# A change to a kernel

A Trainium2 kernel in Tile. Each change is traced through the code before it is run; then its result is given, and at the end why.

## The kernel

This version passes the check below. Parts that the changes do not touch are left out, as marked.

~~~python
import math
from contextlib import ExitStack
import concourse.bass as bass
import concourse.tile as tile
from concourse import mybir
from concourse.masks import make_identity
from concourse._compat import with_exitstack
F32 = mybir.dt.float32
BF16 = mybir.dt.bfloat16
I32 = mybir.dt.int32
U32 = mybir.dt.uint32
FP16 = mybir.dt.float16
# ... lines 13 to 18 left out
C = 256
KC = C // P
H0, D0, CF = 8, 32, 6
# ... lines 22 to 30 left out
def gnn_dense(
    ctx: ExitStack,
# ... lines 33 to 56 left out
):
# ... lines 58 to 66 left out
    ctx.enter_context(tc.manual_schedule())
    const = ctx.enter_context(tc.tile_pool(name="const", bufs=1))
    small = ctx.enter_context(tc.tile_pool(name="small", bufs=4))
    xpool = ctx.enter_context(tc.tile_pool(name="xpool", bufs=1))
    dram = ctx.enter_context(tc.tile_pool(name="scratch", bufs=1, space=DRAM))
# ... lines 72 to 83 left out
    def load_w(pool, src, name):
        w = pool.tile([P, KC, src.shape[1]], F32, name=name)
        nc.scalar.dma_start(w, src.rearrange("(k p) f -> p k f", p=P))
        return w
    def load(pool, src, name):
        t = pool.tile(list(src.shape), F32, name=name)
        nc.scalar.dma_start(t, src)
        return t
    def load_row(pool, src, n, name):
        t = pool.tile([n, src.shape[1]], F32, name=name)
        nc.scalar.dma_start(t, bcast_rows(src, n, src.shape[1]))
# ... lines 95 to 146 left out
        waiting = None
# ... lines 148 to 172 left out
        tiles, steps, nmax, den = {}, {}, {}, {}
# ... lines 174 to 205 left out
    with tc.tile_pool(name="l0", bufs=1) as l0:
# ... lines 207 to 255 left out
                ps = l0ps.tile([P, P], BF16, name="pt")
# ... lines 257 to 309 left out
        ) as ps_t, tc.tile_pool(name="l0_o", bufs=1, space=PSUM) as ps_o:
# ... lines 311 to 315 left out
                    a = l0w.tile([P, CH], I32, name="adj")
# ... lines 317 to 396 left out
    with tc.tile_pool(name="l1", bufs=1) as l1:
# ... lines 398 to 432 left out
        ) as ps_t, tc.tile_pool(
# ... lines 434 to 450 left out
    with tc.tile_pool(name="l2", bufs=1) as l2:
# ... lines 452 to 471 left out
        ) as ps_t, tc.tile_pool(
# ... lines 473 to 520 left out
    with tc.tile_pool(name="l3", bufs=1) as l3:
# ... lines 522 to 543 left out
        ) as ps_t, tc.tile_pool(name="l3_o", bufs=2, space=PSUM) as ps_o:
# ... lines 545 to 549 left out
                    now["mask"] = l3w.tile([P, N], BF16, name="mask")
                    nc.vector.tensor_scalar(now["mask"], e, 0.0, None, op0=OP.is_ge)
# ... lines 552 to 586 left out
RG = 4 * P
EC = 9
# ... lines 589 to 602 left out
def gnn_lists(
    ctx: ExitStack,
# ... lines 605 to 628 left out
):
# ... lines 630 to 634 left out
    NH = NB // HB
    SB = P // SEG
    KP = P
# ... lines 638 to 642 left out
    ctx.enter_context(tc.manual_schedule(engines={nc.tensor.engine}))
    const = ctx.enter_context(tc.tile_pool(name="const", bufs=1))
    small = ctx.enter_context(tc.tile_pool(name="small", bufs=4))
    dram = ctx.enter_context(tc.tile_pool(name="scratch", bufs=1, space=DRAM))
    nc.scalar.preload_act_table_set("natural_log_exp_and_others")
    def load(pool, src, name):
        t = pool.tile(list(src.shape), F32, name=name)
        nc.scalar.dma_start(t, src)
        return t
    def load_row(pool, src, n, name):
        t = pool.tile([n, src.shape[1]], F32, name=name)
        nc.scalar.dma_start(t, bcast_rows(src, n, src.shape[1]))
        return t
    def store(dst, src):
        nc.scalar.dma_start(dst, src)
    def store_two(dst, t, src):
        store(dst[(t - 1) * P : (t + 1) * P, :].rearrange("(i p) c -> p i c", p=P), src)
# ... lines 660 to 697 left out
    g_pool = ctx.enter_context(tc.tile_pool(name="g", bufs=G))
    rows12 = [const.tile([P, 2, ROW1], F32, name=f"row12_{i}") for i in range(2)]
    behind = {}
# ... lines 701 to 703 left out
    def centred(work, xt, mv):
# ... lines 705 to 708 left out
        behind["r"] = nc.vector.tensor_scalar(
# ... lines 710 to 722 left out
        pt = bank(ps, "pt")[:, :C].rearrange("p (k c) -> p k c", k=KC)
# ... lines 724 to 742 left out
    def fetch(pool, src, shape, name, dtype=F32, bufs=3):
        a = pool.tile(shape, dtype, name=name, bufs=bufs)
        nc.sync.dma_start(a, src)
# ... lines 746 to 794 left out
    ) as find, tc.tile_pool(name="work0", bufs=2) as work, tc.tile_pool(
# ... lines 796 to 798 left out
    ) as ps_t, tc.tile_pool(name="a_b", bufs=2, space=PSUM) as ps_b, tc.tile_pool(
        name="a_o", bufs=1, space=PSUM
    ) as ps_o:
# ... lines 802 to 815 left out
        same = keep.tile([P, SB], F32, name="same")
# ... lines 817 to 869 left out
        slot = keep.tile([P, KMAX + KX], F32, name="slot")
# ... lines 871 to 879 left out
        at = keep.tile([P, NT], F32, name="at")
# ... lines 881 to 964 left out
                    fill=0.0, base=base, channel_multiplier=step,
                )
        def later_weights():
            nc.scalar.dma_start(w1_s, w1.rearrange("(k p) f -> p k f", p=P))
            nc.scalar.dma_start(w2_s, w2_t.rearrange("(k p) f -> p k f", p=P))
            a1_s = load(keep, a1, "a1_s")
            a2_s = load(keep, a2, "a2_s")
            b1p_s = load(keep, b1_p, "b1p_s")
            ba_s = load_row(keep, ba1, P, "ba_s")
            nc.scalar.dma_start(bias1, bcast_rows(b1, P, C))
            nc.scalar.dma_start(wcat1[:, :, :C], w1_t.rearrange("(k p) f -> p k f", p=P))
            for row in rows12:
                nc.vector.memset(row[:, :, 0:1], 1.0)
            pairs = {}
            for name, a_s in (("1", a1_s), ("2", a2_s)):
                pairs[name] = keep.tile([P, KC, 2], F32, name=f"pair{name}")
                nc.vector.tensor_copy(pairs[name][:, :, 0], a_s[:, KC : 2 * KC])
                nc.vector.tensor_copy(pairs[name][:, :, 1], a_s[:, 0:KC])
            through(wcat1[:, :, C:], w1_s, lambda k: pairs["1"][:, k, :])
            through(wcat2, w2_s, lambda k: pairs["2"][:, k, :])
            a12 = keep.tile([P, KC], F32, name="a12")
            nc.vector.tensor_add(a12, a1_s[:, 0:KC], a1_s[:, KC : 2 * KC])
            nc.vector.tensor_copy(b1_rep, b1p_s[:, :, None].to_broadcast([P, KC, P]))
            ps = bank(ps_t, "pt")[:, :1]
            for k in range(KC):
                nc.tensor.matmul(
                    ps, lhsT=b1_rep[:, k, :], rhs=a12[:, k : k + 1], start=(k == 0), stop=(k == KC - 1)
                )
            nc.vector.tensor_add(cst, ps, ba_s)
        key_t, kps, masks = {}, {}, {}
        def on_dve(r, k):
            return r < 2 and k % 2 == 0
        def piece(r, k):
            a = find.tile([P, PB, RG], I32, name="adj", bufs=5)
            nc.sync.dma_start(a, adj_l[r, k].rearrange("p (b r) -> p b r", r=RG))
            m = masks[r, k] = find.tile([P, PB, RG], BF16, name="mask", bufs=4)
            if on_dve(r, k):
                nc.vector.tensor_scalar(m, a, 0.0, 0.5, op0=OP.is_gt, op1=OP.subtract)
            else:
                nc.scalar.activation(m, a, AF.Sign, bias=minus_half, scale=1.0)
            if k * PB // (RG // P) == r:
                d = bass.AP(
                    tensor=m.tensor, offset=m.offset + k * PB % (RG // P) * P,
                    ap=[m.ap[0], [RG + P, PB], [1, P]],
                )
                nc.vector.tensor_tensor(
                    d, d, off_diag[0 if on_dve(r, k) else 1][:, None, :].to_broadcast([P, PB, P]),
                    op=OP.min,
                )
        def pack(r, k):
            if k % 2 == 0:
                return
            for b in range((k - 1) * PB, (k + 1) * PB):
                h, at = divmod(b, HB)
                q, j = divmod(at, KP // CT)
                if at == 0:
                    kps[h] = bank(ps_k, "kps")
                    nc.tensor.matmul(kps[h][:KP, :RG], lhsT=lift_b, rhs=ones_b, start=True, stop=False)
                k_b, i = divmod(b, PB)
                nc.tensor.matmul(
                    kps[h][j * CT : (j + 1) * CT, :RG], lhsT=enc[0 if on_dve(r, k_b) else 1][:, q, :],
                    rhs=masks[r, k_b][:, i, :], start=False, stop=(at >= HB - KP // CT),
                )
            del masks[r, k - 1], masks[r, k]
            if (k + 1) * PB % HB == 0:
                h = k * PB // HB
                ps = kps.pop(h)[:KP, :RG]
                some = find.tile([P, RG], F32, name="some", bufs=1)
                nc.scalar.activation(some[:KP], ps, AF.Sign)
                key_t[r, h] = find.tile([P, RG], F32, name="key_t", bufs=2 * NH)
                nc.vector.scalar_tensor_tensor(
                    key_t[r, h][:KP], some[:KP], seg_of[:KP, h : h + 1], ps, op0=OP.mult, op1=OP.add
                )
        def rank(t):
            r, i = divmod(t, RG // P)
            src = bank(ps_t, "pt")[:, : NH * KP]
            for h in range(NH):
                nc.tensor.transpose(
                    src[:, h * KP : (h + 1) * KP], key_t[r, h][:KP, i * P : (i + 1) * P], ident[:KP, :KP]
                )
# ... lines 1045 to 1051 stand in the diff
        of0 = [{} for _ in range(NT)]
        rstd0 = {}
        def norm0(t):
            q, i = divmod(t, 4)
            if i == 0:
                rstd0[q] = (
                    find.tile([P, 4, 2], F32, name="mv0"), find.tile([P, 4], F32, name="rstd0", bufs=3)
                )
            mv, rstd = rstd0[q]
            xt = find.tile([P, C], F32, name="xt", bufs=4)
            nc.sync.dma_start(xt, tile_rows(x_in, t))
            of0[t]["r"] = centred(find, xt, mv[:, i, :])
            if i == 3:
                inverse(rstd, mv[:, :, 1])
        def turn0(t):
            of0[t]["hT"] = transposed(find, ps_t, of0[t].pop("r"))
        def rows0(t):
            rstd = rstd0[t // 4][1][:, t % 4 : t % 4 + 1]
            pp = times(ps_t, of0[t].pop("hT"), wcat0, C + 2 * H0)
            row = find.tile([P, ROW0], F32, name="row0", bufs=3)
            nc.scalar.activation(row[:, : C + H0], pp[:, : C + H0], AF.Copy, scale=rstd)
            nc.scalar.activation(own0[:, t, 0, :H0], pp[:, C + H0 :], AF.Copy, scale=rstd)
            nc.gpsimd.tensor_copy(row[:, C + H0 :], cv[:, t, :])
            store(tile_rows(table0, t), row)
            if t % 4 == 3:
                split(*(own0[:, t - 3 : t + 1, i] for i in range(3)))
        def decode(key, cols, rest):
            t, n = key.shape[1:]
            def tmp(name, dtype=I32):
                return find.tile([P, t * n], dtype, name=f"{name}{n}", tag=f"{name}{n}", bufs=1)
            k_i, seg, top_i, bits = tmp("k_i"), tmp("seg"), tmp("top"), tmp("bits", F32)
            left = tmp("left", F32)
            nc.vector.tensor_copy(k_i.rearrange("p (t k) -> p t k", k=n), key)
            nc.vector.tensor_scalar(
                seg, k_i, SEG, 4, op0=OP.logical_shift_right, op1=OP.logical_shift_left
            )
            nc.vector.tensor_scalar(bits.bitcast(I32), k_i, (1 << SEG) - 1, None, op0=OP.bitwise_and)
            nc.vector.tensor_copy(bits, bits.bitcast(I32))
            nc.vector.tensor_scalar(top_i, bits.bitcast(I32), 23, None, op0=OP.logical_shift_right)
            nc.vector.scalar_tensor_tensor(
                cols, seg.rearrange("p (t k) -> p t k", k=n), -126.0,
                top_i.rearrange("p (t k) -> p t k", k=n), op0=OP.add, op1=OP.add,
            )
            nc.vector.tensor_scalar(top_i, top_i, 23, None, op0=OP.logical_shift_left)
            nc.vector.tensor_sub(bits, bits, top_i.bitcast(F32))
            nc.vector.tensor_sub(
                left.rearrange("p (t k) -> p t k", k=n), key,
                top_i.bitcast(F32).rearrange("p (t k) -> p t k", k=n),
            )
            nc.vector.scalar_tensor_tensor(
                rest, bits.rearrange("p (t k) -> p t k", k=n), 0.0,
                left.rearrange("p (t k) -> p t k", k=n), op0=OP.is_gt, op1=OP.mult,
            )
        lists = {}
        def fails(s, value, bound, op=OP.is_gt):
            nc.vector.scalar_tensor_tensor(bad[:, s], value, bound, bad[:, s], op0=op, op1=OP.add)
        def columns(q, n):
            s = slice(q, q + n)
            K = KMAX + KX
            def tmp(name, *shape):
                return find.tile([P, GT, *shape], F32, name=name, bufs=1)[:, :n]
            cols, rest = tmp("cols", K), tmp("rest", KMAX)
            decode(keys[:, s, :], cols[:, :, :KMAX], rest)
            for i in range(n):
                nc.vector.max(out=more[:, q + i, :], in_=rest[:, i, :])
            more_i = find.tile([P, GT, 8], I32, name="more_i", bufs=1)[:, :n]
            bit_i = find.tile([P, GT, 8, SEG], I32, name="bit_i", bufs=1)[:, :n]
            other = tmp("other", 8, SEG)
            nc.vector.tensor_copy(more_i, more[:, s, :])
            nc.vector.tensor_tensor(
                bit_i, more_i[:, :, :, None].to_broadcast([P, n, 8, SEG]),
                powers[:, None, None, :].to_broadcast([P, n, 8, SEG]), op=OP.bitwise_and,
            )
            nc.vector.tensor_scalar(
                more_i, more_i, SEG, 4, op0=OP.logical_shift_right, op1=OP.logical_shift_left
            )
            nc.vector.tensor_tensor(
                other, more_i[:, :, :, None].to_broadcast([P, n, 8, SEG]),
                col_no[:, None, None, :].to_broadcast([P, n, 8, SEG]), op=OP.add,
            )
            nc.vector.scalar_tensor_tensor(
                other, bit_i, 0.0, other, op0=OP.is_gt, op1=OP.mult
            )
            for i in range(n):
                nc.vector.max(out=cols[:, i, KMAX:], in_=other[:, i].rearrange("p k s -> p (k s)"))
            fails(s, cols[:, :, K - 1], 0.0)
            is_ = find.tile([P, GT, 2, K], F32, name="is_", bufs=1)[:, :n]
            for i, bound in enumerate((0.0, float(NE))):
                nc.vector.tensor_scalar(is_[:, :, i, :], cols, bound, None, op0=OP.is_gt)
            all_, lasts = tmp("all_", 2), find.tile([P, GT, 2], F32, name="lasts")[:, :n]
            nc.vector.tensor_reduce(all_, is_, AX.X, OP.add)
            nc.vector.tensor_reduce(lasts, is_[:, :, :, :KMAX], AX.X, OP.add)
            nc.vector.tensor_sub(degree[:, s, 0], all_[:, :, 0], all_[:, :, 1])
            nc.any.tensor_copy(degree[:, s, 1], all_[:, :, 1])
            both = find.tile([P, GT, 2, K], FP16, name="both")[:, :n]
            nc.vector.tensor_scalar(
                both[:, :, 1, :], cols, float(-MID), FRACTION, op0=OP.add, op1=OP.mult
            )
            lists[q] = (is_, lasts, both)
        def places(q, n):
            s = slice(q, q + n)
            K = KMAX + KX
            is_, lasts, both = lists.pop(q)
            ps = bank(ps_t, "pt")[:, : 4 * n].rearrange("p (a t) -> p a t", a=4)
            nc.tensor.matmul(ps[:, 0, :], lhsT=below, rhs=degree[:, s, 0], start=True, stop=True)
            nc.tensor.matmul(ps[:, 1, :], lhsT=up_to, rhs=degree[:, s, 1], start=True, stop=True)
            for i in range(2):
                nc.tensor.matmul(ps[:, 2 + i, :], lhsT=ones, rhs=degree[:, s, i], start=True, stop=True)
            def tmp(name, *shape):
                return find.tile([P, GT, *shape], F32, name=name, bufs=1)[:, :n]
            end, first, step = tmp("end"), tmp("first", 2), tmp("step", 2)
            nc.vector.tensor_scalar(end, ps[:, 3, :], -1.0, float(HALF), op0=OP.mult, op1=OP.add)
            nc.vector.tensor_scalar(
                end, end, float(LATE * P - HALF), second, op0=OP.min, op1=OP.mult
            )
            nc.vector.scalar_tensor_tensor(
                at[:, s], ps[:, 0, :], room, end, op0=OP.add, op1=OP.add
            )
            nc.vector.tensor_scalar(at_late[:, s], ps[:, 1, :], float(HALF), None, op0=OP.add)
            nc.scalar.copy(of_tile[:, s, :], ps[:, 2:, :].rearrange("p a t -> p t a"))
            for i, a in enumerate((at, at_late)):
                nc.vector.scalar_tensor_tensor(
                    minus[:, s, i], a[:, s], -2.0, degree[:, s, i], op0=OP.mult, op1=OP.subtract
                )
            nc.vector.tensor_sub(first[:, :, 0], at[:, s], lasts[:, :, 1])
            nc.vector.tensor_sub(step[:, :, 0], at_late[:, s], first[:, :, 0])
            nc.vector.tensor_sub(step[:, :, 1], lasts[:, :, 0], degree[:, s, 1])
            nc.vector.tensor_add(first[:, :, 1], at[:, s], step[:, :, 1])
            nc.vector.tensor_sub(step[:, :, 1], at_late[:, s], first[:, :, 1])
            nc.vector.tensor_add(step[:, :, 1], step[:, :, 1], lasts[:, :, 1])
            place_, late = tmp("place_", K), is_[:, :, 1, :]
            for i, (a, b) in enumerate(((0, KMAX), (KMAX, K))):
                shape = [P, n, b - a]
                nc.vector.tensor_tensor(
                    late[:, :, a:b], late[:, :, a:b], step[:, :, i : i + 1].to_broadcast(shape),
                    op=OP.mult,
                )
                nc.vector.tensor_tensor(
                    place_[:, :, a:b], first[:, :, i : i + 1].to_broadcast(shape),
# ... lines 1191 to 1201 stand in the diff
                return find.tile([P, NT], F32, name=name, bufs=1)
            fails(every, keys[:, :, KMAX - 1], 0.0)
            fails(every, more[:, :, 7], 0.0)
            fails(every, at, from_, OP.is_lt)
            fails(every, at_late, floor, OP.is_lt)
            end, over, any_ = tmp("end_"), tmp("over"), tmp("any_")
            nc.vector.tensor_add(end, at, degree[:, :, 0])
            fails(every, end, to)
            fails(every, of_tile[:, :, 0], float(LATE * P))
            nc.vector.tensor_add(over, of_tile[:, :, 0], of_tile[:, :, 1])
            fails(every, over, float(EC * P))
            nc.vector.tensor_add(any_, degree[:, :, 0], degree[:, :, 1])
            nc.vector.tensor_add(any_, any_, loop)
            fails(every, any_, 0.5, OP.is_lt)
        def mark(t):
            st = of0[t]["st"] = find.tile([P, EC * P], BF16, name="st", bufs=7)
            marked(find, t, st)
        def find_edges(t):
            st, both = of0[t]["st"], of0[t].pop("list")
            K = KMAX + KX
            pe = bank(ps_t, "pt")[:, : EC * K].rearrange("p (c k) -> p c k", c=EC)
            nc.tensor.matmul(pe, lhsT=ident_b, rhs=edge, start=True, stop=False)
            for c in range(EC):
                for i in range(2):
                    nc.tensor.matmul(
                        pe[:, c, :], lhsT=st[:, c * P : (c + 1) * P], rhs=both[:, i, :],
                        start=False, stop=(c == EC - 1 and i == 1),
                    )
            near = find.tile([P, EC, K], F32, name="near", bufs=1)
            nc.scalar.activation(near, pe, AF.Abs, bias=half_less, scale=1.0)
            to_col = find.tile([P, EC], F32, name="to_col")
            nc.vector.tensor_reduce(to_col, near, AX.X, OP.min)
            nc.vector.scalar_tensor_tensor(
                to_col, to_col, 1.0 / FRACTION, last_col, op0=OP.mult, op1=OP.min
            )
            nc.vector.tensor_scalar(nbr[:, t, :], to_col, -1.0, 0.0, op0=OP.add, op1=OP.max)
        def begin0(t):
            of0[t]["x"] = fetch(work, tile_rows(x_in, t), [P, C], "x", bufs=4)
            of0[t]["g"] = gather_early(t, table0, ROW0, g_pool)
        def begin0_late(t):
            gather_late(t, of0[t]["g"], table0, ROW0)
        V0 = H0 + CF
        def before0(t):
            st = of0[t].pop("st")
            b = of0[t]["b"] = bank(ps_b, "pb")
            pe = b[:, : (EC + 1) * V0].rearrange("p (c k) -> p c k", c=EC + 1)
            for c in range(EC + 1):
                for i in range(3):
                    lhs = ident_b if c == SELF else st[:, c * P : (c + 1) * P]
                    nc.tensor.matmul(
                        pe[:, c, :], lhsT=lhs, rhs=upper(own0[:, t, i, :]), start=(i == 0),
                        stop=(i == 2 and c < SELF),
                    )
            nc.tensor.matmul(
                pe[:, SELF, :], lhsT=ident_b, rhs=noloop[:, t : t + 1].to_broadcast([P, V0]),
                start=False, stop=True,
            )
            s = of0[t]["s"] = work.tile([P, EC, P], F32, name="s_f")
            for a, b in ((0, 8), (8, EC)):
                pt = bank(ps_t, "pt", BF16)[:, : (b - a) * P].rearrange("p (c r) -> p c r", r=P)
                for c in range(a, b):
                    nc.tensor.transpose(pt[:, c - a, :], st[:, c * P : (c + 1) * P], ident_b)
                nc.scalar.copy(s[:, a:b, :], pt)
        def score0(t):
# ... lines 1266 to 1272 stand in the diff
        def turn_d(t):
            pd = of0[t]["b"][: EC * CF, 160 : 160 + P]
            nc.tensor.transpose(pd, of0[t].pop("d").rearrange("p c f -> p (c f)"), ident)
            d_t = of0[t]["d_t"] = work.tile([EC * CF, P], F32, name="d_t")
            nc.scalar.activation(d_t, pd, AF.Abs)
        def curve(t):
            pc = of0[t]["b"][:, 288 : 288 + EC * H0]
            nc.tensor.matmul(
                pc, lhsT=of0[t].pop("d_t"), rhs=wc_b.rearrange("p c h -> p (c h)"), start=True, stop=True
            )
        def weigh0(t):
            g, e, b = of0[t]["g"], of0[t].pop("e"), of0[t].pop("b")
            K = EC + 1
            pc = b[:, 288 : 288 + EC * H0].rearrange("p (c h) -> p c h", h=H0)
            nc.vector.tensor_add(e[:, :EC, :], e[:, :EC, :], pc)
            w = b[:, 400 : 400 + K * H0].rearrange("p (k h) -> p k h", h=H0)
            nc.scalar.activation(w, e, AF.Exp)
            nc.scalar.activation(g[:, :, C : C + H0], e, AF.Exp)
            gh = heads(g[:, :, :C], H0)
            nc.vector.tensor_mul(gh, gh, w[:, :, :, None].to_broadcast([P, K, H0, D0]))
        def attend0(t):
            g, s_f = of0[t].pop("g"), of0[t].pop("s")
            o = of0[t]["o"] = bank(ps_o, "o")[:, : C + H0]
            summed(o, s_f, g, C + H0, [(ident, g[:, SELF, : C + H0])])
        def finish0(t):
            o, x = of0[t].pop("o"), of0[t].pop("x")
            nc.vector.reciprocal(inv[0][:, t, :], o[:, C:])
            y = work.tile([P, H0, D0], F32, name="y")
            nc.vector.tensor_mul(
                y, o[:, :C].rearrange("p (h d) -> p h d", h=H0),
                inv[0][:, t, :, None].to_broadcast([P, H0, D0]),
            )
            nc.vector.tensor_add(x, x, y.rearrange("p h d -> p (h d)"))
            of0[t]["r"], of0[t]["rstd"] = normed(work, x)
            store(tile_rows(xs[0], t), x)
        def turn1(t):
            of0[t]["hT"] = transposed(work, ps_t, of0[t].pop("r"))
        def rows1(t):
            rstd = of0[t].pop("rstd")
            pp = times(ps_t, of0[t].pop("hT"), wcat1, C + 2)
            row = rows12[t // 2 % len(rows12)][:, t % 2, :]
            nc.scalar.activation(row[:, 1:], pp[:, : C + 1], AF.Copy, scale=rstd)
            nc.scalar.activation(own[0][:, t, 0:1], pp[:, C + 1 :], AF.Identity, bias=cst, scale=rstd)
            if t % 2:
                store_two(table1, t, rows12[t // 2 % len(rows12)])
            if t % 4 == 3:
                split_own(own[0], t, 4)
        plan = []
        def put(when, f, *a):
            plan.append((when, len(plan), f, a))
        per_r = NB // PB
        T_PIECE, T_LATER, FIRST = 2.5, 2.5, 36
        T_ROWS, T_TILE, AHEAD = 2.3, 11.5, 40
        def at_piece(i):
            return 8 + T_PIECE * min(i, FIRST) + T_LATER * max(i - FIRST, 0)
        put(0, constants)
        put(9, lambda: through(wcat0[:, :, C:], w0_s, lambda k: am[:, k, :]))
        put(20, constants_of_lists)
        put(70, later_weights)
        for r in range(NR):
            for k in range(per_r):
                put(at_piece(r * per_r + k), piece, r, k)
                put(at_piece(r * per_r + k) + 2.5, pack, r, k)
        for t in range(NT):
            put(7 + t // 4 * 4 * T_ROWS, norm0, t)
            put(13 + t * T_ROWS, turn0, t)
            put(15.5 + t * T_ROWS, rows0, t)
        groups = [(q, GT) for q in range(0, NT, GT)]
        found = {}
        for q, n in groups:
            for t in range(q, q + n):
                last = at_piece((t // (RG // P) + 1) * per_r - 1) + 7 + 2.5 * (t % (RG // P))
                put(last, rank, t)
            put(last + 1, columns, q, n)
            put(last + 19, places, q, n)
            for t in range(q, q + n):
                found[t] = last + 23
        first = 17 + NE // P * T_ROWS
        begun = {}
        for t in range(NT):
            begun[t] = max(found[t] + 8, begun[t - 1] + T_TILE if t else first)
            when = max(found[t] + 1.5 * (t % 4), begun[t] - AHEAD)
# ... lines 1355 to 1361 stand in the diff
            put(w - 9 + 0, score0, t)
            put(w - 7.8 + 0, turn_d, t)
            put(w + 2, curve, t)
            put(w + 3, weigh0, t)
            put(w + 15, attend0, t)
            put(w + 20, finish0, t)
            put(w + 24.6, turn1, t)
            put(w + 27, rows1, t)
# ... lines 1370 to 1375 stand in the diff
        name="l_s", bufs=1, space=PSUM
    ) as ps_s, tc.tile_pool(name="l_m", bufs=1, space=PSUM) as ps_m:
        total_s = kept.tile([P, C + K3], F32, name="total_s")
        w3_s = kept.tile([P, KC, C], F32, name="w3_s")
        nc.scalar.dma_start(w3_s, w3_t.rearrange("(k p) f -> p k f", p=P))
        wt_s = kept.tile([P, 2 * KC, C], F32, name="wt_s")
        nc.scalar.dma_start(wt_s, wtrans.rearrange("(k p) f -> p k f", p=P))
        b3_s = kept.tile([P, C], F32, name="b3_s")
        nc.scalar.dma_start(b3_s, bcast_rows(b3, P, C))
        def s_chunks(st):
            pt = ps_s.tile([P, EC + 7, P], BF16, name="s_ps")[:, :EC, :]
            for c in range(EC):
                nc.tensor.transpose(pt[:, c, :], st[:, c * P : (c + 1) * P], ident_b)
            return pt
        XT = min(NT, 4)
        def rows_of_x(a, t):
            return a[t * P : (t + XT) * P, :].rearrange("(i p) c -> p i c", p=P)
        def weights():
            return work.tile([P, 2 * (HC + 2) * P], F32, name="sw")
        late_rows = kept.tile([P, LB, 3, ROW1], BF16, name="late_rows")
        col_late = kept.tile([P, NT], F32, name="col_late")
        late_no = kept.tile([P, LB], F32, name="late_no")
        def in_parts(parts, row, rest):
            nc.scalar.copy(parts[0], row)
            nc.vector.tensor_sub(rest, row, parts[0])
            nc.scalar.copy(parts[1], rest)
            nc.vector.tensor_sub(parts[2], rest, parts[1])
        def keep_late(rows, width):
            for b in range(0, LB, 2):
                n = min(LB, b + 2) - b
                row = rows[b // 2 - (LB + 1) // 2][:, 2 - n :, :]
                rest = work.tile([P, 2, ROW1], F32, name="rest", bufs=1)[:, :n, :width]
                in_parts([late_rows[:, b : b + n, i, :width] for i in range(3)], row, rest)
        def go_to(t, to):
            pm = bank(ps_e, "pe")[:, :P]
            nc.tensor.matmul(
                pm, lhsT=col_late[:, t : t + 1].to_broadcast([P, P]), rhs=ident, start=True, stop=True
            )
            nc.vector.tensor_tensor(
                to.rearrange("p (b e) -> p b e", b=LB), pm[:, None, :].to_broadcast([P, LB, P]),
                late_no[:, :, None].to_broadcast([P, LB, P]), op=OP.is_equal,
            )
        def expanded(t, of, width, pool, name):
            to = of.pop("to")
            ps = bank(pool, name)[:, :width]
            for b in range(LB):
                for i in range(3):
                    nc.tensor.matmul(
                        ps, lhsT=to[:, b * P : (b + 1) * P], rhs=late_rows[:, b, i, :width],
                        start=(b == 0 and i == 0), stop=(b == LB - 1 and i == 2),
                    )
            nc.scalar.copy(of["g"][:, LATE, :width], ps)
        def store_x(dst, t, of):
            if t % XT == XT - 1:
                store(rows_of_x(dst, t + 1 - XT), of.pop("all_x"))
        def run(table, width, x_of, steps, first=False, expand=False):
            of = [{} for _ in range(NT)]
            whole = (EC + LB) * P if first or expand else EC * P
            def loads(t):
                two = t // 2 * 2
                if t == two:
                    of[t]["sts"] = work.tile([P, 2, (EC + LB) * P], BF16, name="st", bufs=4)
                    if not first:
                        nc.sync.dma_start(of[t]["sts"][:, :, :whole], rows_of[t // 2][:, :, :whole])
                both = of[two]["sts"][:, t - two, :]
                st, of[t]["to"] = both[:, : EC * P], both[:, EC * P :]
                of[t]["st"] = st
                if first:
                    marked(work, t, st)
                    go_to(t, of[t]["to"])
                    if t > two:
                        store(rows_of[t // 2], of[two]["sts"])
                four = t // XT * XT
                if t == four:
                    of[t]["xs"] = fetch(work, rows_of_x(x_of, t), [P, XT, C], "x")
                of[t]["x"] = of[four]["xs"][:, t - four, :]
                of[t]["all_x"] = of[four]["xs"]
            def begin(t):
                of[t]["g"] = gather_early(t, table, width, g_pool)
            def begin_late(t):
# ... lines 1456 to 1474 left out
        def scores(g, a):
            s = work.tile([P, EC + 1], F32, name="s")
            with ExitStack() as queue:
                for step in behind.values():
                    queue.enter_context(tc.issue_after(step.ins))
# ... lines 1480 to 1484 left out
        ) as ps_t, tc.tile_pool(name="l1_e", bufs=1, space=PSUM) as ps_e:
# ... lines 1486 to 1555 left out
        ) as ps_t:
# ... lines 1557 to 1599 left out
            def signed2(t, of):
# ... lines 1601 to 1604 left out
                behind["scale"] = nc.vector.tensor_scalar(
# ... lines 1606 to 1853 left out
~~~

## The check

Each version is built for the chip and then run in the instruction-level simulator with its race detector on. The run must end, and the outputs must be finite and agree with the reference within bounds. A version can fail by a data race, a semaphore race, a deadlock, NaN or inf, wrong values, a read of memory that it has not written, or a refusal by the build. The simulator fills memory that was never written with NaN and refuses most reads of bytes that still belong to an earlier tile. Tile gives a tile its slot at its first write; tiles of one tag take their slots in the order in which the code first writes them, while other ready work may be reordered; a deadlock over slots is found when the kernel is built. The race detector takes semaphore waits and drains, with what follows from them, as order. Queue order serves between TensorE's matmuls and transposes, except in the row-tile case below; on another engine it does not order a compute instruction's write after an earlier compute instruction's read, whatever the distance. It also counts as data races, when nothing orders them, two engines on one PSUM bank and 32-partition quadrant, reads included; two matmuls from different row tiles of one tiling mode into one bank and quadrant; and two Pool instructions in which different Q7 cores both read or both write the same 16 partitions, the cores being counted from each operand's start partition. A wait on an engine's compute instruction covers its earlier compute instructions. Most reads of SBUF or PSUM bytes last written under another tensor's name are refused, padding included.

## Change 1, to the kernel above

~~~diff
--- before.py
+++ after.py
@@ -1045,7 +1045,7 @@
             left = find.tile([P, NH * KP], F32, name="left", bufs=1)
             for a in range(0, KMAX, 8):
                 best = keys[:, t, a : a + 8]
-                nc.vector.max(out=best, in_=src)
+                behind["lists"] = nc.vector.max(out=best, in_=src)
                 if a + 8 < KMAX:
                     nc.vector.match_replace(out=left, in_to_replace=best, in_values=src, imm_value=-1.0)
                     src = left
@@ -1191,11 +1191,12 @@
                     slot[:, None, a:b].to_broadcast(shape), op=OP.add,
                 )
             nc.vector.tensor_add(place_, place_, late)
-            nc.vector.scalar_tensor_tensor(
+            last = nc.vector.scalar_tensor_tensor(
                 both[:, :, 0, :], is_[:, :, 0, :], float(FAR), place_, op0=OP.mult, op1=OP.add
             )
             for i in range(n):
                 of0[q + i]["list"] = both[:, i]
+            behind["lists"] = last
         def fits():
             every = slice(0, NT)
             def tmp(name):
@@ -1266,7 +1267,10 @@
             g = of0[t]["g"]
             pe = of0[t]["b"][:, : (EC + 1) * V0].rearrange("p (c k) -> p c k", c=EC + 1)
             d = of0[t]["d"] = work.tile([P, EC, CF], F32, name="d")
-            nc.vector.tensor_sub(d, g[:, :EC, C + H0 :], pe[:, :EC, H0:])
+            with ExitStack() as queue:
+                if t < 4:
+                    queue.enter_context(tc.issue_after(behind["lists"].ins))
+                nc.vector.tensor_sub(d, g[:, :EC, C + H0 :], pe[:, :EC, H0:])
             e = of0[t]["e"] = work.tile([P, EC + 1, H0], F32, name="e")
             nc.vector.tensor_add(e, g[:, :, C : C + H0], pe[:, :, :H0])
             nc.vector.scalar_tensor_tensor(e, e, 0.2, e, op0=OP.mult, op1=OP.max)
@@ -1355,7 +1359,7 @@
             put(when, mark, t)
             put(when + 4, find_edges, t)
         for t in range(NT):
-            w = begun[t] + 22
+            w = max(begun[t] + 22, begun[0] + 38 + 6 * t)
             put(begun[t], begin0, t)
             put(max(begun[t] + 0.1, begun[0] + 12), begin0_late, t)
             put(w - 10, before0, t)
@@ -1370,6 +1374,7 @@
         put(found[NT - 1] + 20, fits)
         for _, _, f, a in sorted(plan, key=lambda p: p[:2]):
             f(*a)
+        behind.pop("lists")
         bad_1 = const.tile([P, 1], F32, name="bad_1")
         nc.vector.tensor_reduce(bad_1, bad, AX.X, OP.add)
     with tc.tile_pool(name="work", bufs=2) as work, tc.tile_pool(name="kept", bufs=1) as kept, tc.tile_pool(
~~~

### Trace

1. The diff by hunk.
 - `rank`: stores the vector `max` in `behind["lists"]`; no buffer changes.
 - `places`: names the last `scalar_tensor_tensor` and stores it there too.
 - `score0`: for `t < 4`, the write of `d` sits inside `tc.issue_after(behind["lists"].ins)`.
 - Plan: `w = max(begun[t] + 22, begun[0] + 38 + 6 * t)`. This moves `before0`, `score0`, `turn_d`, `curve`, `weigh0`, `attend0`, `finish0`, `turn1` and `rows1`, which use tags `pb`, `pt`, `s_f`, `d`, `e`, `o`, `y`, `x`, `g` and `st`.
 - After the plan: `behind.pop("lists")`.

2. Names first. Is `behind["lists"]` set before `score0(0)`? `rank(0)` is put no later than the final `last` of its group, and with that `last`, `begun[0] >= found[0] + 8 = last + 31`, so yes. Could `last = ...` in `places` clobber the plan's `last`? It is a local of `places`, so no. The pop keeps `scores`, which walks `behind.values()`, as it was.

3. Does the edge form a cycle? The target is a Vector instruction traced earlier, and `tensor_sub` runs on Vector. The edge points backwards in the code. It is a NoSync edge on one engine and takes away no wait, so no data order is lost. Whether the target can wait for a slot freed later depends on left-out sizes; `rank` writes `left`, `best` and no `both`, which makes it unlikely.

4. New times, with b = `begun[0]` and `begun[t] >= b + 11.5t`. With the minimum spacing:
 - t=0: w = b+38 (was b+22).
 - t=1: b+44 (was 33.5).
 - t=2: b+50 (was 45).
 - t=3: max(56.5, 56) = b+56.5, as before.
 - t=4: b+68, as before; later tiles are likewise unmoved.
 
 TensorE keeps program order here, through `manual_schedule(engines={nc.tensor.engine})`. A slot that only a later TensorE instruction frees is therefore a cycle if an earlier one needs it.

5. `st`, `bufs=7`. `mark(7)` comes no earlier than b+80.5-40 = b+40.5, and `before0(0)` is at b+28. `mark(8)` is at b+52 or later and `before0(1)` at b+34. This closes.

6. `x` has 4 slots. The fetch of x(4) at b+46 now precedes `finish0(0)` at b+58. Its DMA sits on sync, which is not manual, and its data are needed only in `finish0(4)`. `g` is similar: g(4) begins at b+46, before `attend0(0)` at b+53, but TensorE first needs it in `turn_d(4)` at b+60.2. No cycle from these two.

7. `pb`, pool `a_b`, `bufs=2`. `before0(2)` at w-10 = b+40 needs the slot of b(0), whose last TensorE user is `curve(0)` at w+2 = b+40. That is a tie; `sorted(..., key=lambda p: p[:2])` breaks it by index and puts `curve(0)` first. `weigh0(0)` is on Vector and Scalar, so it can run while TensorE stands at `before0(2)`. The tie holds when the sums are exact; with b from `17 + NE // P * 2.3`, rounding across 128 could break it the wrong way. `NE` is left out, so this stays a risk. `before0(3)` at b+46.5 follows `curve(1)` at b+46.

8. `s_f`: `work.tile([P, EC, P], F32, name="s_f")` in `work0`, `bufs=2`. It is written by `nc.scalar.copy(s[:, a:b, :], pt)` in `before0`, and last read as `s_f` by `summed` in `attend0`, on TensorE. The order is now:
 - `before0(0)` b+28, `before0(1)` b+34: both slots are taken.
 - `before0(2)` b+40: s(2) waits for `attend0(0)`.
 - `before0(3)` b+46.5: s(3) waits for `attend0(1)`.
 - `attend0(0)` b+53, `attend0(1)` b+59.
 
 Before the change, `before0(2)` was at b+35 with `attend0(0)` at b+37, and `before0(3)` at b+46.5 came after it. Only one tile ever waited.

9. What do the waiting copies hold? Each `before0` transposes into two `pt` banks, for `((0, 8), (8, EC))`. A bank is freed only by the copy into `s`. From b+40, `before0(2)` keeps two banks; from b+46.5, `before0(3)` keeps two more. None comes free before `attend0(0)`.

10. How many `pt` banks are there? The Trainium skill's PSUM page gives 8 banks per partition. `a_b` takes 2, `a_o` 1 and `ps_k` at least 1, so `ps_t` has at most 4. After `before0(3)` all four are held, and with three the transposes of `before0(3)` themselves cannot be placed.

11. Does any TensorE work between b+46.5 and b+53 need another `pt`? `turn_d`, `curve` and `pack` use `pb` and `kps`. `rank` and `places` use `pt`. The sizes are left out; SEG=16 with `KP = P` suggests 8 segments per block and HB=16. Taking 32 tiles and `per_r` = 8 as an estimate, `rank` times for row group r are 32.5+20r (r up to 4; the later groups continue at the same 2.5 pace), each followed at 2.5, 5 and 7.5, with `places` later. For b=71 the window 117.5 to 124 has `rank` at 117.5 and 120. For b near 81 to 84, `rank(20)` at 132.5 falls inside. For b=91, the window 137.5 to 144 has `rank(23)` at 140. Each candidate is hit.

12. Follow one: `rank(20)`'s transpose needs a `pt` slot. All are held by the copies of s(2) and s(3), which wait for `attend0(0)`. `attend0(0)` stands behind `rank(20)` in TensorE's fixed order. That is a closed circle, and it is found at the build.

13. Weighing. The edge and the pop look harmless, and no new unordered access appears. The retiming lets two tiles wait on `s_f` at once, holding up to all `pt` banks across `rank` work; the tie on `pb` adds a second route to the same end. The exact sizes are unseen, which leaves some room for a pass. The forecast is a slot deadlock at the build.

Verdict before the run: it deadlocks (chance of passing: 24 in 100).

### Result

The version deadlocked.

~~~text
DeadlockException: Deadlock detected!
Tile x_2167 (needed by I-2168, InstDMACopy from kernel.py::745) is waiting for a slot of tag 'x' (without tag= or offset=, a tile's tag is its name) of pool 'work0' (bufs=4); all of that tag's slots are held by x_1466, x_1625, x_1701, x_1902.
Tile g_2584 (needed by I-2612, InstDMACopy from kernel.py::774) is waiting for a slot of tag 'g' (without tag= or offset=, a tile's tag is its name) of pool 'g' (bufs=6); all of that tag's slots are held by g_1468, g_1627, g_1703, g_1904, g_2169, g_2375.
Tile s_f_2075 (needed by I-2085, InstTensorCopy from kernel.py::1265) is waiting for a slot of tag 's_f' (without tag= or offset=, a tile's tag is its name) of pool 'work0' (bufs=2); all of that tag's slots are held by s_f_1804, s_f_1884.
Tile mask_2337 (needed by I-2338, InstActivation from kernel.py::1004) is waiting for a slot of tag 'mask' (without tag= or offset=, a tile's tag is its name) of pool 'find' (bufs=4); all of that tag's slots are held by mask_2122, mask_2138, mask_2259, mask_2284.
Tile adj_2521 (needed by I-2522, InstDMACopy from kernel.py::999) is waiting for a slot of tag 'adj' (without tag= or offset=, a tile's tag is its name) of pool 'find' (bufs=5); all of that tag's slots are held by adj_2335, adj_2356, adj_2369, adj_2481, adj_2498.
Tile pt_2250 (needed by I-2251, InstMatmult from kernel.py::1264) is waiting for a slot of tag 'pt' (without tag= or offset=, a tile's tag is its name) of pool 'a_t' (bufs=3); all of that tag's slots are held by pt_2076, pt_2086, pt_2240.
If the tiles on a line above must be live at the same time, raise bufs= for their tag or give some of them another tag.
  line 1856, in kernel: with tile.TileContext(nc) as tc:
~~~

## Trying a fix

Step 10's three-bank case: `pt_2076` and `pt_2086` wait on `s_f_2075`, `pt_2240` is likely `before0(3)`'s first bank, and `pt_2250` its second. `attend0(0)` stands behind. The slope must put `before0(t+3)` after `attend0(t)`; a third `s_f` would cost SBUF of unseen size.

~~~diff
--- before.py
+++ after.py
@@ -1360,5 +1360,5 @@
             put(when + 4, find_edges, t)
         for t in range(NT):
-            w = max(begun[t] + 22, begun[0] + 38 + 6 * t)
+            w = max(begun[t] + 22, begun[0] + 38 + 8.5 * t)
             put(begun[t], begin0, t)
             put(max(begun[t] + 0.1, begun[0] + 12), begin0_late, t)
~~~

Both arms of `max` now rise by at least 25.5 over three tiles, against the 25 between `before0` and `attend0`, so only one tile waits for `s_f`, holding two of three `pt` banks. Over two tiles `w` rises by at least 17, which removes the tie on `pb`. Tiles 1 to 5 move later; `turn1` and `rows1` may now run with one free bank, which should suffice if their left-out helpers take one each. No space is added. Chance of passing: 83 in 100.

The patched version passed the check.

The pass confirms that the new slope clears this slot deadlock for the check; the patched version was not run on a chip. It cures the fault, keeping the 38 for tile 0 and the edge. At minimum spacing it places tiles 1 to 5 later than change 1 did. A third `s_f` slot is another place to mend, untested. That `turn1` and `rows1` need one bank each was a guess at left-out helpers.

## Why change 1 failed

The rule is in the code and the message: `tc.manual_schedule(engines={nc.tensor.engine})` fixes TensorE's order, and a slot that only a later TensorE instruction frees cannot serve an earlier one. Before the change `w = begun[t] + 22` protected these lines: at minimum spacing `attend0(0)` stood at b+37, after `before0(2)` at b+35 but ahead of `before0(3)` at b+46.5, so one tile at most waited for `s_f`.

On a chip. The build stops while the instructions are being ordered, so no program exists and nothing reaches a chip.

The trace in hindsight. The forecast was right. Step 8 decided it, and step 10's clause "with three the transposes of `before0(3)` themselves cannot be placed" is what happened. Step 9 is false in "keeps two more": `before0(3)` gets one bank and lacks its second, for `pt_2240` and `pt_2250` stand ten numbers apart, as `pt_2076` and `pt_2086` do, and the waiting I-2251 is a transpose of line 1264. Step 10 is false in "all four are held": the message gives `bufs=3`. Step 12 is false in "`rank(20)`'s transpose needs a `pt` slot" as the place of the stop: the instruction named is from line 1264, a transpose of `before0`. Steps 11 and 12 rested on estimated sizes. The message names no `pb` wait, so step 7's tie did not strike; the patched version lacks it, with `before0(2)` at b+45 and `curve(0)` at b+40. Step 6 is false in "`g` is similar": the message gives `g` six slots against four for `x`, so g(4) likely already holds one. The patched version keeps the `issue_after` edge and the place of `score0(0)`, which supports step 3; its `score0` calls for tiles 1 to 3 are placed later, so the edge may have another target there.

To carry over. When a plan is retimed under a fixed TensorE order, count how many tiles reach `before0` ahead of the `attend0` that frees `s_f`, and add up the `pt` banks that their waiting copies hold against that tag's slots.
